# A change to a kernel

A Trainium2 kernel in raw Bass. Each change is traced through the code before it is run; then its result is given, and at the end why.

## The inputs

From the reference program:

~~~python
kernel_name = 'mk_vit_tower_d1_tok_img768_r4_92568a'
~~~

The reference program's inputs, by name, type and shape:

~~~text
x: float32 [16, 3, 64, 64]
L0_tok_W0: float32 [64, 48]
L0_tok_b0: float32 [64]
L0_tok_W1: float32 [64, 192]
L0_tok_b1: float32 [64]
L0_tok_W2: float32 [64, 768]
L0_tok_b2: float32 [64]
L0_tok_Wf: float32 [192, 192]
L0_tok_bf: float32 [192]
L0_tok_idx0: int32 [4096]
L0_tok_idx1: int32 [1024]
L0_tok_idx2: int32 [256]
L0_attn_w_inp: float32 [1, 192, 576]
L0_attn_b_inp: float32 [576]
L0_attn_w_out: float32 [1, 192, 192]
L0_attn_b_out: float32 [192]
L0_attn_omega: float32 [16, 16]
L0_ffn_v_w: float32 [192]
L0_ffn_v_b: float32 []
L0_ffn_gate_w: float32 [192, 8]
L0_ffn_gate_b: float32 [8]
L0_ffn_w1: float32 [8, 192, 768]
L0_ffn_b1: float32 [8, 768]
L0_ffn_w2: float32 [8, 768, 192]
L0_ffn_b2: float32 [8, 192]
L0_ffn_out_w: float32 [2, 192]
L0_ffn_out_b: float32 [192]
L0_ffn_bk_scale: float32 [192]
~~~

## The kernel

This version passes the check below. Parts that the changes do not touch are left out, as marked.

~~~python
from contextlib import ExitStack
import numpy as np
import concourse.bass as bass
from concourse import mybir
F32, F32R, BF16 = mybir.dt.float32, mybir.dt.float32r, mybir.dt.bfloat16
U32, I32 = mybir.dt.uint32, mybir.dt.int32
ALU = mybir.AluOpType
ACT = mybir.ActivationFunctionType
AX = mybir.AxisListType.X
P = 128
B, T, D = 16, 256, 192
NT = B * T // P
TJ = T // P
KH = D // 2
EMB = 64
H, DH, NF = 12, 16, 16
HW = NF + 1
VW = DH + 1
GH = 4
NG = H // GH
HC = H // 2
NE, FF = 8, 768
# ... lines 23 to 26 left out
XW = D + EMB
NTILE = (2 * B * T + NE * (TW - 1)) // TW
EPS_F, EPS_LN = 1e-6, 1e-5
UNITS = B
UF = NE * FF // UNITS
UT = UF // P
V_MAX, FEAT_CLAMP = 3.0, 10.0
def upsampling(n_in):
# ... lines 35 to 40 left out
    np.add.at(a, (i0, np.arange(T)), np.float32(1) - w)
    np.add.at(a, (i1, np.arange(T)), w)
    return a
def wait_apart(eng, sem, value):
    eng.wait_ge(sem, value)
    eng.nop(nofuse=True)
def tokens_block(nc, a, keep, c, h_dram, x2_dram, tbl_dram):
# ... lines 48 to 54 stand in the diff
        def borrow(rows, *shape):
            n = int(np.prod(shape))
            at[0] += n
            names = "abcd"[:len(shape)]
            return lent[0:rows, at[0] - n:at[0]].rearrange(f"p ({' '.join(names)}) -> p {' '.join(names)}",
                                                           **dict(zip(names, shape)))
        t2 = borrow(48, B, 2, P)
        fine = borrow(P, B, T)
        r0 = borrow(P, TJ, B, 64)
        t1 = borrow(96, B, 2, 64)
        hs = borrow(P, B, TJ, D)
# ... lines 66 to 70 left out
        w1 = sb("w1", [96, 2, EMB])
        w2 = sb("w2", [48, 16, EMB])
        bias = sb("bias", [P, 3])
        up2 = sb("up2", [P, TJ, 16])
        top = sb("top", [P, B, EMB])
        wf02 = sb("wf02", [P, D])
        wf1 = sb("wf1", [EMB + 1, D])
        o1 = sb("o1", [EMB + 1, B * 64])
        mix = sb("mix", [P, B, D])
        early = mix[:].rearrange("p b d -> p (b d)")[0:KH]
        wqk_t = early[:, 0:4 * (D + 1)].rearrange("p (n d) -> p n d", n=4)
# ... lines 82 to 91 stand in the diff
        const_ready, zeros_ready = sem("ident_ready"), sem("zeros_ready")
        regrouped0, regrouped1, up2_spread = sem("regrouped0"), sem("regrouped1"), sem("up2_spread")
        group_done, group_out = sem("group_done"), [sem("group_out_v"), sem("group_out_a")]
# ... lines 95 to 105 stand in the diff
        def wait_out(eng, *which):
            for par in range(2):
                n = [number[g] for g in which if number[g] % 2 == par]
                if n:
                    eng.wait_ge(group_out[par], max(n) // 2 + 1)
        @block.sync
        def _(sp):
            sp.dma_start(idx[:], a["idx"].bitcast(U32)).then_inc(idx_in, 16)
            for dst, src in ((w2[:], a["w2"]), (w1[:], a["w1"]), (bias[:], a["tok_b"]), (up2[:], a["up2"]),
                             (wf02[0:EMB], a["wf"][0:EMB]), (wf02[EMB:P], a["wf"][2 * EMB:]),
                             (wf1[0:EMB], a["wf"][EMB:2 * EMB]), (wf1[EMB:EMB + 1], a["bf"])):
# ... lines 117 to 140 stand in the diff
                    b = slice(4 * q, 4 * q + 4)
                    wait_out(sp, ("h", 8 * t + 2 * q), ("h", 8 * t + 2 * q + 1))
                    sp.dma_start(h_half[:, b, t], hs[:, b, t]).then_inc(h_out[1 + q if t else 0], 16)
                    if t and q == 1:
                        sp.wait_ge(h_out[0], 16 * (B // 4))
# ... lines 146 to 149 left out
        def _(pool):
# ... lines 151 to 155 left out
            nc.gpsimd.tensor_copy(ident_r[:], made[:]).then_inc(const_ready, 1)
            nc.gpsimd.iota(pad_id[:], [[1, NSLOT // P]], base=0, channel_multiplier=NSLOT // P).then_inc(pad_id_ready, 1)
            pool.wait_ge(idx_in, 16)
            def gather(out, src, col, done):
                pool.indirect_dma_start(out=out, out_offset=None, in_=src,
                                        in_offset=bass.IndirectOffsetOnAxis(ap=idx[:, col:col + 1], axis=0)
                                        ).then_inc(done, 16)
            for j in range(2):
# ... lines 164 to 179 stand in the diff
            g.memset(c["minus_half"][:], -0.5).then_inc(const_made, 1)
            g.iota(c["eight"][:], [[1, NE]], base=0, channel_multiplier=0,
                   allow_small_or_imprecise_dtypes=True).then_inc(const_made, 1)
            g.iota(c["region"][:], [[REGION, NE]], base=0, channel_multiplier=0,
                   allow_small_or_imprecise_dtypes=True).then_inc(const_made, 1)
# ... lines 185 to 187 left out
            half = HC * NF // 2
# ... lines 189 to 192 left out
            g.affine_select(out=block_mask[:], in_=block_mask[:], compare_op=ALU.is_ge, fill=0.0, base=0,
                            pattern=[[-NF, HC], [0, VW]], channel_multiplier=1).then_inc(const_shaped, 1)
# ... lines 195 to 199 left out
            g.affine_select(out=block_mask[:], in_=block_mask[:], compare_op=ALU.is_gt, fill=0.0, base=NF,
                            pattern=[[NF, HC], [0, VW]], channel_multiplier=-1).then_inc(const_cut, 1)
            pool.wait_ge(const_cut, 1)
        @block.tensor
        def _(pe):
            pe.wait_ge(const_ready, 3)
            for n, (what, k) in enumerate(groups):
# ... lines 207 to 209 left out
                if what == "t2":
# ... lines 211 to 215 left out
                elif what == "t1":
# ... lines 217 to 220 left out
                elif what == "p2":
                    wait_out(pe, ("t2", 6), ("t2", 7))
                    pe.wait_ge(params_in, 16 * 8)
                    v = t2.rearrange("q b j (e t) -> q j e b t", e=8)
                    for j in range(16):
                        last = pe.matmul(ps[EMB:P, 0:B * 16], w2[:, j], v[:, j % 2, j // 2], start=j == 0, stop=j == 15)
                elif what == "p1":
                    wait_out(pe, ("t1", 2), ("t1", 3))
                    for j in range(2):
                        last = pe.matmul(ps[0:EMB, :], w1[:, j], t1[:, 8 * k:8 * k + 8, j], start=j == 0, stop=j == 1)
                elif what == "fold":
                    rows = KH + k
                    pe.wait_ge(att_in, 16 * (HC + 7))
                    pe.wait_ge(omega_ready, 1)
                    for m in range(4):
                        last = pe.matmul(ps[0:rows, m * HC * HW:(m + 1) * HC * HW], wqk_t[:, m, k * KH:k * KH + rows],
                                         omega.rearrange("d h f -> d (h f)"), start=True, stop=True)
                elif what == "mix":
                    if k == 0:
                        wait_out(pe, ("p2", 0), ("p1", 0), ("p1", 1))
                        pe.wait_ge(top_in, 16)
                        pe.wait_ge(zeros_ready, 2)
                    for m in range(2):
                        b, cut = 2 * k + m, slice(m * D, (m + 1) * D)
                        pe.matmul(ps[0:EMB, cut], top[:, b], wf02[:], start=True, stop=True)
                        last = pe.matmul(ps[EMB:P, cut], o1[:, b * 64:(b + 1) * 64], wf1[:], start=True, stop=True)
                elif what == "t0":
# ... lines 248 to 251 left out
                    for m in range(4):
                        last = pe.transpose(ps[0:EMB, m * P:(m + 1) * P], r0[:, t, 4 * n4 + m], ident[:])
                else:
                    t, n2 = k // 8, k % 8
                    if k == 0:
                        pe.wait_ge(up1_in, 16)
                    wait_out(pe, ("t0", 4 * t + n2 // 2), ("mix", n2))
                    for m in range(2):
# ... lines 260 to 274 stand in the diff
                    t, half = k // 4, slice(8 * par, 8 * par + 8)
                    if t == 0:
                        eng.wait_ge(params_in, 16 * 8)
                        copy(r0[:, par, :, 48:], up2[:, par].unsqueeze(1).broadcast_to([P, B, 16])).then_inc(up2_spread, 1)
                    eng.wait_ge(got0[t], 16 * 16)
                    copy(r0[:, t, half, 0:48].rearrange("p b (j e) -> p b j e", e=3),
                         g0[:, t].rearrange("p j (b e) -> p b j e", e=3)[:, half]).then_inc(regrouped0, 1)
                eng.wait_ge(group_done, n + 1)
                if what == "t2":
                    ins = copy(t2[:, 2 * k:2 * k + 2].rearrange("q b j p -> q (b j p)"), ps[0:48, :])
                elif what == "t1":
                    ins = copy(t1[:, 4 * k:4 * k + 4].rearrange("q b j p -> q (b j p)"), ps[0:96, :])
                elif what == "p2":
                    eng.wait_ge(params_in, 16 * 8)
                    eng.wait_ge(zeros_ready, 1)
                    ins = add_bias(top[EMB:P, :, 48:], ps[EMB:P, 0:B * 16].rearrange("e (b t) -> e b t", b=B), bias[EMB:P, 2:3])
                elif what == "p1":
                    eng.wait_ge(params_in, 16 * 8)
                    ins = add_bias(o1[0:EMB, k * 512:(k + 1) * 512], ps[0:EMB, :], bias[0:EMB, 1:2])
                elif what == "fold":
                    ins = scale(c["wqkv"][0:KH + k, k, 0:2 * H * HW], ps[0:KH + k, 0:2 * H * HW], float(DH) ** -0.25)
                elif what == "mix":
                    ins = copy(mix[:, 2 * k:2 * k + 2].rearrange("p b d -> p (b d)"), ps[:, 0:2 * D])
                elif what == "t0":
                    t, n4 = k // 4, k % 4
# ... lines 300 to 346 stand in the diff
    CF = HC * NF
    CV = HC * VW
# ... lines 349 to 354 stand in the diff
        eps_col, eight, region, minus_half, entry = (c[n] for n in ("eps_col", "eight", "region", "minus_half", "entry"))
        wqkv, w_out, w_gate, h_out = c["wqkv"], c["w_out"], c["w_gate"], c["h_out"]
        hb = c["hb"]
        stats, mv, rstd1 = sb("stats", [P, TJ, 6]), sb("mv", [P, TJ, 2]), sb("rstd1", [P, TJ])
        var_eps = {n: sb("var_eps_" + n, [P, TJ]) for n in ("rstd1_ready", "rstd2_ready")}
        xn = sb("xn", [P, TJ, D])
        xn_t = sb("xn_t", [KH + 1, 2, T])
        top = sb("top", [P, 2 * H])
        top_k = sb("top_k", [P, 1])
        shift = sb("shift", [P, 2 * H])
        feat = [sb(f"feat{j}", [P, 2 * H, NF]) for j in range(TJ)]
        split = [sb(f"split{j}", [P, 2 * H, 3, NF], F32R) for j in range(TJ)]
        values = sb("values", [P, 2, TJ * H + 1, VW])
# ... lines 368 to 373 left out
        den = sb("den", [P, TJ * H])
        att = sb("att", [P, TJ, D])
        att_t = sb("att_t", [KH + 1, 2, T])
        stats2, mv2, rstd2 = sb("stats2", [P, TJ, 6]), sb("mv2", [P, TJ, 2]), sb("rstd2", [P, TJ])
        xn2 = sb("xn2", [P, TJ, D])
        xn2_t = sb("xn2_t", [KH + 1, 2, T])
# ... lines 380 to 384 left out
        ex_i, row_i = keep["ex_i"], keep["row_i"]
# ... lines 386 to 393 left out
        R = [FA[:, 0:512], FA[:, 512:1024], FB[:, 0:512], FB[:, 512:1024]]
        past = FA[0:1, 512:512 + NTILE * NE].rearrange("p (n e) -> p n e", e=NE)
        S = [ps(f"s{i}", [P, GH, P]) for i in range(2)]
        AB = ps("ab", [P, 512])
        M = ps("misc", [P, 512])
        names = """setup xn_ready xnT_done xnT_out qk_done v_done v_out top_done shift_done
            feat_raw exp_done hi_ready lo_ready qT_done kT_done qf_done qT_out kT_out qf_out state_done state_out
# ... lines 401 to 407 stand in the diff
        SPARE = 4 * P - 2 * VW
        def sched(eng, emit):
            emit(0, True, False, False, False)
            emit(1, True, True, False, False)
            emit(2, True, True, True, False)
            emit(3, True, True, True, True)
            with eng.Fori(4, B - 1) as i:
# ... lines 415 to 419 left out
        fixed = lambda i: isinstance(i, int)
        known = lambda i: min(i, B) if fixed(i) else i
        @block.sync
        def _(sp):
            def load_h(b):
                sp.dma_start(hb[:, b % 4], h_dram[:, bass.ds(b, 1)].rearrange("p b (j d) -> p (b j) d", j=TJ)
                             ).then_inc(s["h_in"], 16)
            def emit(i, one, two, tail, choice):
                if one and not (fixed(i) and i == B - 1):
                    if not fixed(i) or i >= 3:
# ... lines 430 to 432 left out
                    if fixed(i) and i == 3:
                        for q in range(1, B // 4):
                            sp.wait_ge(h_out[1 + q], 16)
                    load_h(i + 1)
                if one:
# ... lines 438 to 443 stand in the diff
                                 hb[:, (i + 2) % 4]).then_inc(s["h2_stored"], 16)
                    wait_apart(sp, s["xn2_ready"], i - 1)
                    rows = x2_tokens[bass.ds(i - 2, 1)].rearrange("b p j d -> (b p) j d")
                    sp.dma_start(rows[:, :, 0:D], xn2[:]).then_inc(s["x2_stored"], 16)
                    sp.dma_start(rows[:, :, D:XW], xn2[:, :, P:D]).then_inc(s["x2_stored"], 16)
# ... lines 449 to 452 left out
        def _(pool):
            g = nc.gpsimd
            g.memset(values[:, :, 0:TJ * H, DH:VW], 1.0).then_inc(s["setup"], 1)
            g.memset(values[:, :, TJ * H:], 0.0).then_inc(s["setup"], 1)
            pool.wait_ge(s["setup"], 2)
            g.memset(xn_t[KH:KH + 1], 1.0).then_inc(s["setup"], 1)
            pool.wait_ge(s["setup"], 3)
            g.memset(att_t[KH:KH + 1], 1.0).then_inc(s["setup"], 1)
            pool.wait_ge(s["setup"], 4)
            g.memset(xn2_t[KH:KH + 1], 1.0).then_inc(s["setup"], 1)
            pool.wait_ge(s["setup"], 5)
            def rstd(ready, b, mv, out, sem_name, count):
                wait_apart(pool, s[sem_name], count)
                g.tensor_scalar(var_eps[ready][:], mv[:, :, 1], EPS_LN, None, ALU.add).then_inc(s[ready], 1)
                pool.wait_ge(s[ready], 2 * b + 1)
                g.tensor_tensor(out[:], var_eps[ready][:], minus_half[:], ALU.pow).then_inc(s[ready], 1)
            def low_part(i, j):
                wait_apart(pool, s["hi_ready"], 4 * i + 2 * j + 2)
                for n, c in ((0, 1), (1, 2)):
                    own = slice(n * H, (n + 1) * H)
                    g.tensor_tensor(split[j][:, own, c], feat[j][:, own], split[j][:, own, 0].bitcast(F32), ALU.subtract
                                    ).then_inc(s["lo_ready"], 1)
            rstd("rstd1_ready", 0, mv, rstd1, "norm_step", 4)
            for n in range(3):
                g.memset(sums[n], 0.0).then_inc(s["table_set"], 1)
            g.iota(tile_no, [[1, NTILE]], base=0, channel_multiplier=0,
                   allow_small_or_imprecise_dtypes=True).then_inc(s["table_set"], 1)
            def store_slots(j):
                for k in range(2):
                    pool.indirect_dma_start(
                        out=tbl_dram, in_=entry[:, k, j], in_offset=None,
# ... lines 484 to 489 stand in the diff
                if choice:
                    if not fixed(i) or i >= 4:
                        pool.wait_ge(s["scattered"], 64 * (i - 3))
                    wait_apart(pool, s["rows_ready"], 3 * (i - 2))
# ... lines 494 to 498 left out
                if one:
                    low_part(i, 0)
                    wait_apart(pool, s["high"], i + 1)
                    v = lambda c: w2s[:, bass.ds(i, 1), :, c * D:(c + 1) * D].rearrange("k u f d -> k (u f) d")
                    g.tensor_tensor(v(1), raw[:], v(0).bitcast(F32), ALU.subtract).then_inc(s["low"], 1)
# ... lines 504 to 509 stand in the diff
            first = AB[:, o:o + 2 * VW].rearrange("p (n v) -> p n v", v=VW)
            part, seg, col = first.ap
            return bass.AP(tensor=first.tensor, offset=first.offset, ap=[part, (SPARE - o, 2), seg, col])
        @block.tensor
        def _(pe):
            pe.wait_ge(s["setup"], 5)
            pe.wait_ge(s["cleared"], 1)
            def turn(dst, src, n=KH):
                for c in range(2):
                    for j in range(TJ):
                        last = pe.transpose(dst[0:KH, c * T + j * P:c * T + (j + 1) * P],
                                            src[:, j, c * KH:(c + 1) * KH], ident[:])
                return last
            def emit(i, one, two, tail, choice):
                b = i - 1
                def score(n):
# ... lines 526 to 529 left out
                    if not (fixed(i) and i == 1) or n >= 2:
# ... lines 531 to 542 left out
                def average(n):
                    j, g = n // NG, n % NG
                    if n == 0:
                        if not fixed(i) or i >= 2:
# ... lines 547 to 550 left out
                    for r in range(GH):
                        h = j * H + g * GH + r
                        own_and_zeros = values[:, (i + 1) % 2, h:TJ * H + 1:TJ * H - h]
# ... lines 554 to 557 left out
                def qk(j):
                    for c in range(2):
                        last = pe.matmul(R[1 - j][:, 0:2 * H * HW], xn_t[0:KH + c, c, j * P:(j + 1) * P],
                                         wqkv[0:KH + c, c, 0:2 * H * HW], start=c == 0, stop=c == 1)
# ... lines 562 to 714 left out
                if one:
# ... lines 716 to 720 left out
                    for c in range(2):
                        last = pe.matmul(M[0:CF, c * CV:(c + 1) * CV], feat[0][:, H + c * HC:H + (c + 1) * HC].rearrange("p h f -> p (h f)"),
                                         values[:, i % 2, c * HC:(c + 1) * HC].rearrange("p h v -> p (h v)"),
# ... lines 724 to 729 left out
            last.then_inc(s["count_done"], 1)
        @block.scalar
        def _(act):
            def emit(i, one, two, tail, choice):
                b = i - 1
                def features(j):
# ... lines 736 to 739 left out
                    if not (fixed(i) and i == 0):
# ... lines 741 to 743 left out
                    for n, at in ((0, slice(0, 3, 2)), (1, slice(0, 2))):
                        own = slice(n * H, (n + 1) * H)
                        act.copy(split[j][:, own, at], feat[j][:, own].unsqueeze(2).broadcast_to([P, H, 2, NF])
                                 ).then_inc(s["hi_ready"], 1)
                def keys_out(j):
# ... lines 749 to 751 left out
                    act.copy(kf_t[:, :, j * P:(j + 1) * P], FB[0:CF, 0:NP * P].rearrange("p (n t) -> p n t", n=NP)
                             ).then_inc(s["kT_out"], 1)
                def queries_out(j):
# ... lines 755 to 757 left out
                    for r in range(2):
                        last = act.activation(qb_t[:, :, j, r], FA[0:CF, 0:NP * P].rearrange("p (n t) -> p n t", n=NP),
                                              ACT.Copy, scale=own_head[:, r:r + 1])
# ... lines 761 to 764 left out
                if tail:
                    act.wait_ge(s["attT_done"], i - 1)
                    act.copy(att_t[0:KH].rearrange("d c t -> d (c t)"), R[2][0:KH]).then_inc(s["attT_out"], 1)
                if fixed(i) and i == B + 1:
                    ratio(i - 3)
                if one:
                    act.wait_ge(s["xnT_done"], i + 1)
# ... lines 772 to 777 stand in the diff
                    features(0)
                if tail:
                    act.wait_ge(s["xn2T_done"], i - 1)
                    act.copy(xn2_t[0:KH].rearrange("d c t -> d (c t)"), R[3][0:KH]).then_inc(s["xn2T_out"], 1)
                if one:
# ... lines 783 to 786 left out
                if tail and not (fixed(i) and i == B):
                    ratio(i - 2)
                if one:
# ... lines 790 to 793 left out
                    act.copy(qf_t[:], FA[0:CF, NP * P:(NP + 2) * P].rearrange("p (c t) -> p c t", c=2)).then_inc(s["qf_out"], 1)
            sched(act, emit)
        @block.vector
        def _(dve):
            v = nc.vector
            v.memset(count[:], 0.0).then_inc(s["cleared"], 1)
            def norm_stats(src, stats, mv, sem_name, b):
                for j in range(TJ):
                    v.bn_stats(stats[:, j], src[:, j]).then_inc(s[sem_name], 1)
# ... lines 803 to 805 left out
            def norm_apply(src, mv, rstd, dst, sem_name, done, rstd_ready, b):
                dve.wait_ge(s[rstd_ready], 2 * (b + 1))
                for j in range(TJ):
                    v.tensor_scalar(dst[:, j], src[:, j], mv[:, j, 0:1], rstd[:, j:j + 1], ALU.subtract, ALU.mult
# ... lines 810 to 815 left out
            def apply1(b):
                if not (fixed(b) and b == 0):
# ... lines 818 to 820 left out
            def feature_scores(i, j):
                sc = R[1 - j][:, 0:2 * H * HW].rearrange("p (h f) -> p h f", f=HW)
                n = 8 * i + 4 * j
                dve.wait_ge(s["qk_done"], TJ * i + j + 1)
                v.tensor_reduce(top[:], sc[:, :, 0:NF], AX, ALU.max).then_inc(s["top_done"], 1)
                dve.wait_ge(s["top_done"], n + 1)
                v.tensor_reduce(top_k[:], top[:, H:], AX, ALU.max).then_inc(s["top_done"], 1)
                v.tensor_tensor(shift[:, 0:H], sc[:, 0:H, NF], top[:, 0:H], ALU.add).then_inc(s["top_done"], 1)
                dve.wait_ge(s["top_done"], n + 3)
                v.tensor_scalar(shift[:, H:], sc[:, H:, NF], top_k[:, 0:1], None, ALU.add).then_inc(s["top_done"], 1)
# ... lines 831 to 834 left out
                v.tensor_tensor(feat[j][:], sc[:, :, 0:NF], bc(shift[:], NF), ALU.subtract).then_inc(s["shift_done"], 1)
            def mask(i, n):
                dve.wait_ge(s["s_done"], 6 * (i - 1) + n + 1)
                if not (fixed(i) and i == 1) or n >= 2:
                    dve.wait_ge(s["av_done"], 6 * (i - 1) + n - 1)
                v.tensor_tensor(masked[n % 2], S[n % 2][:], causal[:].unsqueeze(1).broadcast_to([P, GH, P]), ALU.mult
                                ).then_inc(s["s_out"], 1)
            def emit(i, one, two, tail, choice):
                more = one and not (fixed(i) and i == B - 1)
                if fixed(i) and i == B:
# ... lines 845 to 858 left out
                if fixed(i) and i == B + 1:
# ... lines 860 to 874 left out
                if one:
# ... lines 876 to 879 left out
                    norm2(i - 2)
                if one:
                    feature_scores(i, 1)
                if two:
                    mask(i, 3)
                if more:
                    stats1(i + 1)
                if tail:
                    top_two(i - 2)
                if two:
                    mask(i, 4)
                if two:
                    mask(i, 5)
                if tail:
# ... lines 894 to 898 left out
            def take_state(b):
                dve.wait_ge(s["state_done"], b + 1)
                if not fixed(b) or b >= 1:
                    dve.wait_ge(s["av_done"], 6 * (b - 1) + 2)
                v.tensor_tensor(state[:], M[0:CF, 0:2 * CV].rearrange("p (c x) -> p c x", c=2),
                                block_mask[:].rearrange("p h v -> p (h v)").unsqueeze(1).broadcast_to([CF, 2, CV]),
                                ALU.mult).then_inc(s["state_out"], 1)
            def normalise(b):
                ab = AB[:].rearrange("p (j x) -> p j x", j=TJ)[:, :, 0:H * VW].rearrange("p j (h v) -> p j h v", v=VW)
# ... lines 908 to 910 left out
                v.tensor_scalar(by_j, ab[:, :, :, DH], EPS_F * NF, None, ALU.add).then_inc(s["att_step"], 1)
# ... lines 912 to 914 left out
                if not fixed(b) or b >= 1:
                    dve.wait_ge(s["attT_done"], b)
                v.tensor_tensor(att[:].rearrange("p j (h d) -> p j h d", d=DH), ab[:, :, :, 0:DH],
                                by_j.unsqueeze(3).broadcast_to([P, TJ, H, DH]), ALU.mult
                                ).then_inc(s["att_ready"], 1)
            def project(b):
                h2 = hb[:, b % 4] if fixed(b) else hb[:, (b + 4) % 4]
                dve.wait_ge(s["proj_done"], b + 1)
                v.tensor_tensor(h2, h2, R[2][:, 0:TJ * D].rearrange("p (j d) -> p j d", j=TJ), ALU.add
# ... lines 924 to 926 left out
            def norm2(b):
                h2 = hb[:, b % 4] if fixed(b) else hb[:, (b + 4) % 4]
                if not fixed(b) or b >= 1:
# ... lines 930 to 933 left out
            def top_two(b):
# ... lines 935 to 941 left out
                v.tensor_tensor(gap[:], best[:, :, 1], best[:, :, 0], ALU.subtract).then_inc(s["gap_ready"], 1)
                v.tensor_scalar(pot[:, bass.ds(b, 1)].rearrange("p b j -> p (b j)"), lg[:, :, NE], -V_MAX, V_MAX,
                                ALU.max, ALU.min).then_inc(s["logit_out"], 1)
            def choose(b):
# ... lines 946 to 950 left out
                v.tensor_tensor(chosen[:], pick[:, 0], pick[:, 1], ALU.add).then_inc(s["chosen_ready"], 1)
            def place(b):
                n = 4 * b
                dve.wait_ge(s["prefix_done"], b + 1)
                v.tensor_tensor(slot_e[:], M[:, 0:TJ * NE].rearrange("p (j e) -> p j e", j=TJ),
                                region[:].unsqueeze(1).broadcast_to([P, TJ, NE]), ALU.add).then_inc(s["slots_ready"], 1)
                v.tensor_tensor(count[:], count[:], chosen[:], ALU.add).then_inc(s["counted"], 1)
                wait_apart(dve, s["prob_ready"], b + 1)
                v.tensor_scalar(total[:], prob[:], 1.0, None, ALU.add).then_inc(s["place_step"], 1)
# ... lines 960 to 967 left out
                v.tensor_reduce(slot_f[:], sel[:], AX, ALU.add).then_inc(s["place_step"], 1)
# ... lines 969 to 972 left out
                v.tensor_tensor(entry[:, 1, :, 1], prob[:], entry[:, 0, :, 1], ALU.mult).then_inc(s["rows_ready"], 1)
# ... lines 974 to 977 left out
            def then(ins):
                n_step[0] += 1
                ins.then_inc(s["table_step"], 1)
                dve.wait_ge(s["table_step"], n_step[0])
            dve.wait_ge(s["table_set"], 4)
            dve.wait_ge(s["count_done"], 1)
# ... lines 984 to 996 left out
            v.tensor_copy(ex_i[:], ex_f).then_inc(s["table_ready"], 1)
# ... lines 998 to 1001 left out
            v.tensor_copy(row_i[:], row_f).then_inc(s["table_ready"], 1)
def experts_block(nc, a, keep, x2_dram, tbl_dram, out, v_dram, run_dram):
    ident_r, pot, ex_i, row_i = keep["ident_r"], keep["pot"], keep["ex_i"], keep["row_i"]
# ... lines 1005 to 1009 left out
    YR, XR, TR = 4, 4, 16
# ... lines 1011 to 1015 left out
    with ExitStack() as ctx:
        sb = lambda n, s, d=F32: ctx.enter_context(nc.sbuf_tensor("e_" + n, s, d))
        ps = lambda n, s: ctx.enter_context(nc.psum_tensor("e_" + n, s, F32))
        sem = lambda n: ctx.enter_context(nc.semaphore(n))
        w1h, w1l, w1s = (keep[n][:].rearrange("p (e u) f -> p e (u f)", e=NE) for n in ("w1h", "w1l", "w1s"))
        w2s = keep["w2s"][:].rearrange("p (e u) f d -> p e (u f) d", e=NE)
# ... lines 1022 to 1027 left out
        at = [0]
# ... lines 1029 to 1053 left out
        raw_b2, scale, spec_bias = y[:, 1, 0], y[:, 1, 1], y[:, 2, 0]
# ... lines 1055 to 1070 left out
        s = {n: sem("f_" + n) for n in names}
        tag_in = [sem(f"f_tag_in{n}") for n in range(TR)]
        x_in = [sem(f"f_x_in{k}") for k in range(XR)]
# ... lines 1074 to 1076 left out
        def _(sp):
            for i in range(NTILE):
                if i == 2:
# ... lines 1080 to 1087 left out
                    sp.dma_start(scale, a["bk_scale"].broadcast_to([P, D])).then_inc(s["spec_w_in"], 16)
# ... lines 1089 to 1106 left out
                sp.dma_start(tag[:, i % TR], tbl_dram[bass.ds(at, TW)].rearrange("(j p) c -> p j c", j=2)).then_inc(tag_in[i % TR], 16)
        @block.gpsimd
        def _(pool):
# ... lines 1110 to 1113 left out
            g.tensor_tensor(row_of[:], ident[:, 0:NE], ident[:, 32:32 + NE], ALU.add).then_inc(s["row_of_ready"], 1)
# ... lines 1115 to 1122 left out
            def add_spectrum(n):
                pool.wait_ge(s["spec_ready"], n + 1)
                for k in range(0, KP, KP // 2):
                    at = n * KP + k
                    pool.dma_start(out_rows[:, at * D:(at + KP // 2) * D], spec[:, k:k + KP // 2].rearrange("p k d -> p (k d)"),
                                   accum_op=ALU.add).then_inc(s["added"], 16)
# ... lines 1129 to 1131 left out
            for i in range(NTILE):
# ... lines 1133 to 1143 left out
                for j in range(2):
                    pool.indirect_dma_start(out=out, in_=y[:, i % YR, j], in_offset=None,
                                            out_offset=bass.IndirectOffsetOnAxis(ap=tag[:, i % TR, j, 0:1].bitcast(U32), axis=0),
                                            compute_op=ALU.add).then_inc(s["y_out"], 16)
# ... lines 1148 to 1212 left out
        def _(act):
# ... lines 1214 to 1216 left out
            act.copy(pot_t, Y[0:NT, 0, 0:P]).then_inc(s["pot_ready"], 1)
            def high(i):
                act.wait_ge(s["x_turned"], i + 1)
                act.copy(xh[:], XT[:]).then_inc(s["x_high"], 1)
            high(0)
            act.wait_ge(s["bias_in"], 16)
            def emit(i, front, back_):
                if front:
# ... lines 1225 to 1227 left out
                    for f in range(FT):
                        act.wait_ge(s["hid_done"], FT * i + f + 1)
                        act.activation(hid[:, f], HID[:, f % 4, f // 4], ACT.Gelu_apprx_tanh,
                                       bias=b1[:, bass.ds(e, 1), f]).then_inc(s["hid_ready"], 1)
# ... lines 1232 to 1249 left out
        def _(dve):
            g = nc.vector
            def low_x(i):
# ... lines 1253 to 1255 left out
                g.tensor_tensor(xl[:], XT[:, 0], xh[:, 0].bitcast(F32), ALU.subtract).then_inc(s["x_low"], 1)
                g.tensor_tensor(xl1[:], XT[:, 1], xh[:, 1].bitcast(F32), ALU.subtract).then_inc(s["x_low"], 1)
            expert = {}
            def stage(i):
# ... lines 1260 to 1262 left out
                for n, w in enumerate((w1h, w1l, w1s)):
                    g.tensor_copy(w1[:, i % 2, n], w[:, bass.ds(e, 1)].rearrange("p e f -> p (e f)").bitcast(F32)).then_inc(s["staged"], 1)
# ... lines 1265 to 1352 left out
            def chain_part(i):
# ... lines 1354 to 1375 left out
                if i == 13:
                    chain_terms()
                    g.tensor_reduce(run[:, :, :, 1], terms, AX, ALU.add).then_inc(s["run_ready"], 1)
# ... lines 1379 to 1393 left out
            g.tensor_tensor(spec_bias, spec_bias, scale, ALU.mult).then_inc(s["b2_step"], 1)
            g.tensor_tensor(w_spec[:], w_spec[:], scale.unsqueeze(1).broadcast_to([P, 2, D]), ALU.mult).then_inc(s["spec_w"], 1)
            dve.wait_ge(s["b2_in"], 32)
            dve.wait_ge(s["b2_step"], 1)
            g.tensor_tensor(raw_b2, raw_b2, spec_bias, ALU.add).then_inc(s["b2_step"], 1)
# ... lines 1399 to 1401 left out
            g.tensor_tensor(b2[32:32 + NE], raw_b2[32:32 + NE], b2[32:32 + NE].bitcast(F32), ALU.subtract).then_inc(s["b2_low"], 1)
            for i in range(NTILE + 1):
                if i < NTILE:
                    for f in range(0, FT, 2):
                        dve.wait_ge(s["hid_high"], 3 * i + f // 2 + 1)
                        g.tensor_tensor(hl[:, f:f + 2].rearrange("p f t -> p (f t)"), hid[:, f:f + 2].rearrange("p f t -> p (f t)"),
                                        hh[:, f:f + 2].rearrange("p f t -> p (f t)").bitcast(F32), ALU.subtract).then_inc(s["hid_low"], 1)
                        if f == 0 and i + 1 < NTILE:
                            low_x(i + 1)
                if i > 0:
                    for j in range(2):
                        dve.wait_ge(s["low_ready"], 2 * (i - 1) + j + 1)
                        own = y[:, (i - 1) % YR, j]
                        g.scalar_tensor_tensor(out=own, in0=Y[:, j, 0:D], scalar=tag[:, (i - 1) % TR, j, 1:2], in1=own,
                                               op0=ALU.mult, op1=ALU.add).then_inc(s["y_ready"], 1)
                if i < NTILE:
                    g.tensor_copy(pick[:], row_of[:, bass.ds(expert[i], 1)].broadcast_to([P, P])).then_inc(s["picked"], 1)
# ... lines 1419 to 1421 left out
def vit_layer(nc, a, out):
# ... lines 1423 to 1426 left out
    with ExitStack() as ctx:
        sb = lambda n, s: ctx.enter_context(nc.sbuf_tensor(n, s, F32))
        ident_r = ctx.enter_context(nc.sbuf_tensor("ident", [P, P], F32R))
        count = ctx.enter_context(nc.sbuf_tensor("count", [P, TJ, NE], BF16))
        pot = sb("pot", [P, B, TJ])
        w1 = {n: ctx.enter_context(nc.sbuf_tensor("x_" + n, [P, UNITS, UF], F32R)) for n in ("w1h", "w1l", "w1s")}
        w2s = ctx.enter_context(nc.sbuf_tensor("x_w2s", [P, UNITS, UT, 2 * D], F32R))
        ex_i, row_i = (ctx.enter_context(nc.sbuf_tensor(n, [1, NTILE], I32)) for n in ("ex_i", "row_i"))
        keep = dict(ident_r=ident_r, count=count, pot=pot, w2s=w2s, ex_i=ex_i, row_i=row_i, **w1)
        with ExitStack() as inner:
            sb = lambda n, s, d=F32: inner.enter_context(nc.sbuf_tensor("c_" + n, s, d))
            c = dict(causal=sb("causal", [P, P], BF16), before=sb("before", [P, P], BF16), ones=sb("ones", [P, P], BF16),
                     block_mask=sb("block_mask", [HC * NF, HC, VW], BF16), own_head=sb("own_head", [HC * NF, 2]),
                     eps_col=sb("eps_col", [P, 1]), eight=sb("eight", [P, NE]), region=sb("region", [P, NE]),
                     minus_half=sb("minus_half", [P, TJ]), entry=sb("entry", [P, 2, TJ, 2]),
                     wqkv=sb("wqkv", [KH + 1, 2, 2 * H * HW + D]), w_out=sb("w_out", [KH + 1, 2, D]),
                     w_gate=sb("w_gate", [KH + 1, 2, NE + 1]), hb=sb("hb", [P, 4, TJ, D]),
                     h_in=inner.enter_context(nc.semaphore("h_in")),
                     h_out=[inner.enter_context(nc.semaphore(f"h_out{n}")) for n in range(1 + B // 4)])
            tokens_block(nc, a, keep, c, h_dram, x2_dram, tbl_dram)
            attention_block(nc, a, keep, c, h_dram, out, x2_dram, tbl_dram)
        experts_block(nc, a, keep, x2_dram, tbl_dram, out, v_dram, run_dram)
def layouts(i):
# ... lines 1450 to 1452 left out
    for n, p in enumerate((1, 2, 4)):
# ... lines 1454 to 1459 left out
    o["w1"] = c(i["L0_tok_W1"].T.reshape(2, KH, EMB).transpose(1, 0, 2))
    o["w2"] = c(i["L0_tok_W2"].T.reshape(16, 48, EMB).transpose(1, 0, 2))
# ... lines 1462 to 1467 left out
    o["wqk_t"] = c(np.concatenate([w.T, b[:, None]], 1)[:2 * D].reshape(4, KH, D + 1).transpose(1, 0, 2))
    def halves(w, b):
        n = w.shape[1]
        return np.concatenate([w.reshape(2, KH, n).transpose(1, 0, 2), np.broadcast_to(b, (1, 2, n))], 0)
    o["wv"] = halves(w[:, 2 * D:], b[2 * D:])
    o["w_out"] = halves(i["L0_attn_w_out"][0], i["L0_attn_b_out"])
    o["w_gate"] = halves(np.concatenate([i["L0_ffn_gate_w"], i["L0_ffn_v_w"][:, None]], 1),
                         np.append(i["L0_ffn_gate_b"], i["L0_ffn_v_b"]))
    o["omega_t"] = c(i["L0_attn_omega"].T)
    o["ew1"] = i["L0_ffn_w1"].transpose(1, 0, 2).reshape(D, UNITS, UF)
    o["ew2"] = i["L0_ffn_w2"].reshape(NE, FF // P, P, D).transpose(2, 0, 1, 3).reshape(P, UNITS, UT, D)
    o["eb1_t"], o["eb2"] = i["L0_ffn_b1"].reshape(NE, FF // P, P).transpose(2, 0, 1), i["L0_ffn_b2"]
    o["out_wb"] = np.concatenate([i["L0_ffn_out_w"], i["L0_ffn_out_b"][None]])
    o["bk_scale"] = i["L0_ffn_bk_scale"].reshape(1, D)
    return {n: c(v) for n, v in o.items()}
# ... lines 1483 to 1489 stand in the diff
    out = nc.dram_tensor("result", (B * T + TW, D), F32, kind="ExternalOutput").ap()
    vit_layer(nc, a, out)
    r = run_bass_kernel_spmd(nc, [{"in_" + n: v for n, v in arrays.items()}], core_ids=[0])
    return r.results[0]["result"][0:B * T].reshape(B, T, D)
~~~

## The check

Each version is built for the chip and then run in the instruction-level simulator with its race detector on. The run must end, and the outputs must be finite and agree with the reference within bounds. A version can fail by a data race, a semaphore race, a deadlock, NaN or inf, wrong values, a read of memory that it has not written, or a refusal by the build. The simulator fills memory that was never written with NaN and refuses most reads of bytes that still belong to an earlier tile.

## Change 1, to the kernel above

~~~diff
--- before.py
+++ after.py
@@ -48,7 +48,7 @@
     with ExitStack() as ctx:
         sb = lambda n, s, d=F32: ctx.enter_context(nc.sbuf_tensor("t_" + n, s, d))
         sem = lambda n: ctx.enter_context(nc.semaphore(n))
-        ident_r, ew1 = keep["ident_r"], keep
+        ident_r = keep["ident_r"]
         ident, made = ident_r[:].bitcast(F32), sb("made", [P, P])
         lent = keep["w2s"][:].rearrange("p n u d -> p (n u d)").bitcast(F32)
         at = [0]
@@ -82,10 +82,6 @@
         omega = early[:, 4 * (D + 1):4 * (D + 1) + HC * HW].rearrange("p (h f) -> p h f", h=HC)
         omega_sum = early[:, 4 * (D + 1) + HC * HW:4 * (D + 1) + HC * HW + HC]
         pad_id, pads, no_row = sb("pad_id", [P, NSLOT // P], I32), sb("pads", [P, NSLOT // P, 2]), sb("no_row", [P, XW])
-        w1h, w1l, w1s = (ew1[n][:].rearrange("p (e u) f -> p e (u f)", e=NE) for n in ("w1h", "w1l", "w1s"))
-        RING = 4
-        raw = hs.rearrange("p b j d -> p (b j d)").rearrange("p (n r f) -> p n r f", n=2, r=RING)
-        raw_a, raw_b = raw[:, 0], raw[:, 1]
         bank = [ctx.enter_context(nc.psum_tensor(f"tk{i}", [P, 512], F32)) for i in range(8)]
         idx_in, params_in, up1_in, top_in = sem("idx_in"), sem("params_in"), sem("up1_in"), sem("top_in")
         got1, got2, got0 = sem("got1"), sem("got2"), [sem(f"got0_{t}") for t in range(TJ)]
@@ -95,11 +91,10 @@
         att_in, omega_zero, omega_ready = sem("att_in"), sem("omega_zero"), sem("omega_ready")
         const_made, const_shaped, const_cut, eps_ready = sem("const_made"), sem("const_shaped"), sem("const_cut"), sem("eps_ready")
         h_out = c["h_out"]
-        raw_in, w1_high, w1_low = [sem(f"raw_in{n}") for n in range(RING)], sem("w1_high"), sem("w1_low")
         pad_id_ready, pads_ready, pads_out = sem("pad_id_ready"), sem("pads_ready"), sem("pads_out")
         block = ctx.enter_context(nc.Block())
-        groups = [("t2", k) for k in range(8)] + [("t1", k) for k in range(4)] + \
-            [("p2", 0), ("p1", 0), ("p1", 1), ("fold", 0), ("fold", 1)] + [("mix", k) for k in range(8)]
+        groups = [("t2", k) for k in range(8)] + [("fold", 0), ("fold", 1)] + [("t1", k) for k in range(4)] + \
+            [("p2", 0), ("p1", 0), ("p1", 1)] + [("mix", k) for k in range(8)]
         for t in range(TJ):
             groups += [("t0", 4 * t + k) for k in range(4)] + [("h", 8 * t + k) for k in range(8)]
         number = {g: n for n, g in enumerate(groups)}
@@ -117,24 +112,16 @@
                 sp.dma_start(dst, src).then_inc(params_in, 16)
             sp.dma_start(top[0:EMB], a["w0_b0"].unsqueeze(1).broadcast_to([EMB, B, EMB])).then_inc(top_in, 16)
             sp.dma_start(fine[EMB:P], a["up1"].unsqueeze(1).broadcast_to([EMB, B, T])).then_inc(up1_in, 16)
+            sp.wait_ge(omega_zero, 1)
+            for h in range(HC):
+                sp.dma_start(omega[h * NF:(h + 1) * NF, h, 0:NF], a["omega_t"]).then_inc(att_in, 16)
+            sp.dma_start(wqk_t, a["wqk_t"]).then_inc(att_in, 16)
+            for dst, src in ((c["wqkv"][:, :, 2 * H * HW:], a["wv"]), (c["w_out"][:], a["w_out"]), (c["w_gate"][:], a["w_gate"])):
+                for rows in (slice(0, KH), slice(KH, KH + 1)):
+                    sp.dma_start(dst[rows], src[rows]).then_inc(att_in, 16)
             sp.wait_ge(pads_ready, 3)
             sp.dma_start(tbl_dram.rearrange("(p n) c -> p (n c)", p=P), pads[:].rearrange("p n c -> p (n c)")).then_inc(pads_out, 16)
             sp.dma_start(x2_dram[B * T:].rearrange("(j p) c -> p j c", j=2), no_row[:].unsqueeze(1).broadcast_to([P, 2, XW])).then_inc(pads_out, 16)
-            of_expert = lambda rows, e: a["ew1"][rows, 2 * e:2 * e + 2].rearrange("k u f -> k (u f)")
-            for e in range(NE):
-                if e == RING:
-                    sp.wait_ge(omega_zero, 1)
-                    for h in range(HC):
-                        sp.dma_start(omega[h * NF:(h + 1) * NF, h, 0:NF], a["omega_t"]).then_inc(att_in, 16)
-                    sp.dma_start(wqk_t, a["wqk_t"]).then_inc(att_in, 16)
-                    for dst, src in ((c["wqkv"][:, :, 2 * H * HW:], a["wv"]), (c["w_out"][:], a["w_out"]), (c["w_gate"][:], a["w_gate"])):
-                        for rows in (slice(0, KH), slice(KH, KH + 1)):
-                            sp.dma_start(dst[rows], src[rows]).then_inc(att_in, 16)
-                if e >= RING:
-                    sp.wait_ge(w1_low, 2 * (e - RING + 1))
-                sp.dma_start(raw_a[:, e % RING], of_expert(slice(0, P), e)).then_inc(raw_in[e % RING], 16)
-                for r in (0, EMB):
-                    sp.dma_start(raw_b[r:r + EMB, e % RING], of_expert(slice(P, D), e)).then_inc(raw_in[e % RING], 16)
             h_half = h_dram.rearrange("p b (j d) -> p b j d", j=TJ)
             for t in range(TJ):
                 for q in range(B // 4):
@@ -164,16 +151,12 @@
                 gather(g2[:, j].rearrange("p b q -> p (b q)"), a["x2"], 40 + j, got2)
             pool.wait_ge(const_ready, 3)
             pool.wait_ge(pad_id_ready, 1)
-            nc.gpsimd.memset(top[EMB:P], 0.0).then_inc(zeros_ready, 1)
-            pool.wait_ge(zeros_ready, 1)
-            nc.gpsimd.memset(o1[EMB:EMB + 1], 1.0).then_inc(zeros_ready, 1)
             for j in range(8):
                 gather(g1[:, j].rearrange("p b q -> p (b q)"), a["x1"], 32 + j, got1)
             for t in range(TJ):
                 for j in range(16):
                     gather(g0[:, t, j], a["x0"], t * 16 + j, got0[t])
             g = nc.gpsimd
-            pool.wait_ge(zeros_ready, 2)
             shaped = [c[n] for n in ("causal", "before", "ones", "block_mask", "own_head")]
             for tile in shaped:
                 g.memset(tile[:], 1.0).then_inc(const_made, 1)
@@ -260,15 +243,14 @@
                         b = 2 * n2 + m
                         last = pe.matmul(ps[:, m * D:(m + 1) * D], fine[:, b, t * P:(t + 1) * P], mix[:, b], start=True, stop=True)
                 last.then_inc(group_done, 1)
-        weights_before = {("t1", 0): (0,), ("t1", 1): (0,), ("p2", 0): range(1, NE), ("p1", 0): range(1, NE)}
-        def copy_out(eng, par, copy, add_bias, scale, weights):
+        def copy_out(eng, par, copy, add_bias, scale, sum_omega):
             for n, (what, k) in enumerate(groups):
                 if n % 2 != par:
                     continue
                 ps = bank[n % 8]
-                for e in weights_before.get((what, k), ()):
-                    weights(e)
-                if what == "t1" and k == par and par == 0:
+                if what == "fold" and k == 0:
+                    sum_omega()
+                if what == "t1" and k == 0:
                     eng.wait_ge(got1, 16 * 8)
                     copy(r1[:], g1[:].rearrange("p j b q -> p b j q")).then_inc(regrouped1, 1)
                 if what == "t0" and k % 4 == (par - number[("t0", k - k % 4)]) % 2:
@@ -300,47 +282,35 @@
                     ins = copy(fine[0:EMB, 4 * n4:4 * n4 + 4, t * P:(t + 1) * P], ps[0:EMB, :].rearrange("q (b p) -> q b p", b=4))
                 else:
                     t, n2 = k // 8, k % 8
-                    if k < 2:
-                        eng.wait_ge(w1_low, 2 * NE)
                     ins = copy(hs[:, 2 * n2:2 * n2 + 2, t], ps[:, 0:2 * D].rearrange("p (b d) -> p b d", b=2))
                 ins.then_inc(group_out[par], 1)
         @block.vector
         def _(dve):
             dve.memset(omega, 0.0).then_inc(omega_zero, 1)
+            dve.memset(top[EMB:P], 0.0).then_inc(zeros_ready, 1)
+            dve.memset(o1[EMB:EMB + 1], 1.0).then_inc(zeros_ready, 1)
             dve.wait_ge(pad_id_ready, 1)
             dve.tensor_scalar(pads[:, :, 0].bitcast(I32), pad_id[:], TW - 1, B * T, ALU.bitwise_and, ALU.bitwise_or).then_inc(pads_ready, 1)
             dve.memset(pads[:, :, 1], 0.0).then_inc(pads_ready, 1)
             dve.memset(no_row[:], 0.0).then_inc(pads_ready, 1)
             dve.memset(c["eps_col"][:], EPS_F).then_inc(eps_ready, 1)
-            def low_parts(e):
-                dve.wait_ge(w1_high, 2 * e + 1)
-                dve.tensor_tensor(w1l[:, e], raw_a[:, e % RING], w1h[:, e].bitcast(F32), ALU.subtract).then_inc(w1_low, 1)
-                dve.wait_ge(w1_high, 2 * e + 2)
-                dve.tensor_tensor(w1s[EMB:P, e], raw_b[EMB:P, e % RING], w1s[EMB:P, e].bitcast(F32), ALU.subtract
-                                  ).then_inc(w1_low, 1)
-            def low_and_omega(e):
-                low_parts(e)
-                if e == NE - 1:
-                    dve.wait_ge(att_in, 16 * (HC + 7))
-                    dve.tensor_reduce(omega_sum, omega[:, :, 0:NF], AX, ALU.add).then_inc(omega_zero, 1)
-                    dve.wait_ge(omega_zero, 2)
-                    dve.tensor_scalar(omega[:, :, NF], omega_sum, 0.5, None, ALU.mult).then_inc(omega_ready, 1)
+            def sum_omega():
+                dve.wait_ge(att_in, 16 * (HC + 7))
+                dve.tensor_reduce(omega_sum, omega[:, :, 0:NF], AX, ALU.add).then_inc(omega_zero, 1)
+                dve.wait_ge(omega_zero, 2)
+                dve.tensor_scalar(omega[:, :, NF], omega_sum, 0.5, None, ALU.mult).then_inc(omega_ready, 1)
             copy_out(dve, 0, lambda o, i: dve.tensor_copy(o, i),
                      lambda o, i, s: dve.tensor_scalar(o, i, s, None, ALU.add),
-                     lambda o, i, f: dve.tensor_scalar(o, i, f, None, ALU.mult), low_and_omega)
+                     lambda o, i, f: dve.tensor_scalar(o, i, f, None, ALU.mult), sum_omega)
         @block.scalar
         def _(act):
-            def high_parts(e):
-                act.wait_ge(raw_in[e % RING], 48 * (e // RING + 1))
-                act.copy(w1h[:, e], raw_a[:, e % RING]).then_inc(w1_high, 1)
-                act.copy(w1s[:, e], raw_b[:, e % RING]).then_inc(w1_high, 1)
             copy_out(act, 1, lambda o, i: act.copy(o, i),
                      lambda o, i, s: act.activation(o, i, ACT.Identity, bias=s),
-                     lambda o, i, f: act.mul(o, i, f), high_parts)
+                     lambda o, i, f: act.mul(o, i, f), None)
 def attention_block(nc, a, keep, c, h_dram, out, x2_dram, tbl_dram):
     ident_r, count, pot = keep["ident_r"], keep["count"], keep["pot"]
     ident = ident_r[:].bitcast(F32)
-    w2s = keep["w2s"]
+    w2s, w1h, w1l, w1s = (keep[n] for n in ("w2s", "w1h", "w1l", "w1s"))
     out_tokens = out[0:B * T].rearrange("(b j p) d -> b p j d", j=TJ, p=P)
     x2_tokens = x2_dram[0:B * T].rearrange("(b j p) d -> b p j d", j=TJ, p=P)
     NP = H // 2
@@ -349,6 +319,7 @@
     with ExitStack() as ctx:
         sb = lambda n, s, d=F32: ctx.enter_context(nc.sbuf_tensor("a_" + n, s, d))
         raw = sb("raw", [P, UT, D])
+        raw1 = sb("raw1", [P, 2, UF])
         ps = lambda n, s: ctx.enter_context(nc.psum_tensor("a_" + n, s, F32))
         sem = lambda n: ctx.enter_context(nc.semaphore(n))
         causal, before, ones, block_mask, own_head = (c[n] for n in ("causal", "before", "ones", "block_mask", "own_head"))
@@ -401,7 +372,7 @@
             s_done s_out av_done att_ready attT_done attT_out proj_done h2_ready xn2_ready xn2T_done xn2T_out logit_done
             logit_out found gap_ready prob_ready picked chosen_ready counted slots_ready prefix_done place_step rows_ready
             scattered h2_stored x2_stored cleared tail rstd1_ready rstd2_ready norm_step att_step
-            raw_in high low table_set count_done table_step table_ready""".split()
+            raw_in high low raw1_in high1 low1 table_set count_done table_step table_ready""".split()
         s = {n: sem("b_" + n) for n in names}
         s["h_in"] = c["h_in"]
         block = ctx.enter_context(nc.Block())
@@ -438,6 +409,12 @@
                     if not (fixed(i) and i == 0):
                         wait_apart(sp, s["low"], i)
                     sp.dma_start(raw[:], a["ew2"][:, bass.ds(i, 1)].rearrange("k u f d -> k (u f) d")).then_inc(s["raw_in"], 16)
+                    if not (fixed(i) and i == 0):
+                        wait_apart(sp, s["low1"], 2 * i)
+                    of_unit = lambda rows: a["ew1"][rows, bass.ds(i, 1)].rearrange("k u f -> k (u f)")
+                    sp.dma_start(raw1[:, 0], of_unit(slice(0, P))).then_inc(s["raw1_in"], 16)
+                    for r in (0, EMB):
+                        sp.dma_start(raw1[r:r + EMB, 1], of_unit(slice(P, D))).then_inc(s["raw1_in"], 16)
                 if tail:
                     wait_apart(sp, s["h2_ready"], i - 1)
                     sp.dma_start(out_tokens[bass.ds(i - 2, 1)].rearrange("b p j d -> (b p) j d"),
@@ -484,6 +461,7 @@
                         out_offset=bass.IndirectOffsetOnAxis(ap=slot[:, k, j:j + 1], axis=0)
                     ).then_inc(s["scattered"], 16)
             def emit(i, one, two, tail, choice):
+                unit = lambda w: w[:, bass.ds(i, 1)].rearrange("k u f -> k (u f)")
                 late = fixed(i) and i >= B and tail
                 if late:
                     rstd("rstd2_ready", i - 2, mv2, rstd2, "tail", 5 * (i - 2) + 4)
@@ -504,6 +482,12 @@
                     if not (fixed(i) and i == B - 1):
                         rstd("rstd1_ready", i + 1, mv, rstd1, "norm_step", 5 * (i + 1) + 4)
                     low_part(i, 1)
+                    wait_apart(pool, s["high1"], 2 * i + 2)
+                    g.tensor_tensor(unit(w1l), raw1[:, 0], unit(w1h).bitcast(F32), ALU.subtract).then_inc(s["low1"], 1)
+                    pool.wait_ge(s["low1"], 2 * i + 1)
+                    g.tensor_tensor(unit(w1s)[EMB:P], raw1[EMB:P, 1], unit(w1s)[EMB:P].bitcast(F32), ALU.subtract
+                                    ).then_inc(s["low1"], 1)
+                    pool.wait_ge(s["low1"], 2 * i + 2)
             sched(pool, emit)
             pool.wait_ge(s["scattered"], 16 * 4 * B)
         def beside(o):
@@ -772,6 +756,9 @@
                     act.copy(xn_t[0:KH].rearrange("d c t -> d (c t)"), R[0][0:KH]).then_inc(s["xnT_out"], 1)
                     act.wait_ge(s["raw_in"], 16 * (i + 1))
                     act.copy(w2s[:, bass.ds(i, 1), :, 0:D].rearrange("k u f d -> k (u f) d"), raw[:]).then_inc(s["high"], 1)
+                    act.wait_ge(s["raw1_in"], 48 * (i + 1))
+                    for n, w in enumerate((w1h, w1s)):
+                        act.copy(w[:, bass.ds(i, 1)].rearrange("k u f -> k (u f)"), raw1[:, n]).then_inc(s["high1"], 1)
                     act.wait_ge(s["v_done"], i + 1)
                     act.copy(values[:, i % 2, 0:TJ * H, 0:DH], R[3][:, 0:TJ * D].rearrange("p (h d) -> p h d", d=DH)
                              ).then_inc(s["v_out"], 1)
@@ -1483,7 +1470,7 @@
 def kernel(**inputs):
     import concourse.bacc as bacc
     from concourse.bass_utils import run_bass_kernel_spmd
-    nc = bacc.Bacc("TRN2", target_bir_lowering=False, num_devices=1, dynamic_dma_scratch_size=8192)
+    nc = bacc.Bacc("TRN2", target_bir_lowering=False, num_devices=1, dynamic_dma_scratch_size=4096)
     arrays = layouts({n: np.asarray(v) for n, v in inputs.items()})
     a = {n: nc.dram_tensor("in_" + n, v.shape, mybir.dt.from_np(v.dtype), kind="ExternalInput").ap()
          for n, v in arrays.items()}
~~~

### Trace

1. Hunks in order.
 - Tokens: the `ew1`, `w1h/w1l/w1s`, `RING` and `raw_a/raw_b` aliases on `hs` go, as do semaphores `raw_in{n}`, `w1_high`, `w1_low`.
 - `groups`: the two folds move to numbers 8 and 9.
 - sync: the `att_in` loads move up; the w1 ring loads go.
 - gpsimd: the `top`/`o1` memsets and the `zeros_ready` waits go; DVE takes the memsets.
 - `copy_out`: `sum_omega` runs at fold 0; the `w1_low` wait before `hs` goes.
 - Attention: `raw1` [128,2,384]; semaphores `raw1_in`, `high1`, `low1`; three loads on sync, two copies on ACT, two subtractions on Pool per unit.
 - `kernel`: `dynamic_dma_scratch_size` goes from 8192 to 4096.

2. Group numbers. t2 is 0–7, fold 8–9, t1 10–13, p2 14, p1 15–16, mix 17–24, t0 from 25. The total before mix stays 17, so the parity test of t0 and h is unchanged. Fold 0 is even, so DVE (`par` 0) calls `sum_omega`. ACT meets only fold 1 of the folds, where `k == 0` is false, so its `None` is never called. t1 0 is number 10, DVE again, and it does the `r1` regroup exactly once. `wait_out` computes from `number`, so p2, p1 and mix waits follow the new order. The general PE bank wait is in lines left out.

3. Does fold at number 8 deadlock? PE waits for `att_in` 16*(HC+7) = 208 and `omega_ready` 1. The loads count 6 omega + 1 `wqk_t` + 6 = 13, and 13*16 = 208. Sync needs only `omega_zero` 1, given by the first DVE instruction, before `pads_ready`. DVE, after copies 0, 2, 4, 6, waits 208, reduces (`omega_zero` 2), waits 2, scales, and signals `omega_ready`. Nothing in that chain waits on fold, so no cycle appears.

4. Memory of fold. `wqk_t` and `omega` sit in `mix[0:KH]`. The first writer of `mix` proper is mix 0, number 17, after `group_done` 18. TensorE matmuls complete in program order (the Trainium skill's TensorE page), so fold's reads are finished by then. DVE's own omega work precedes `omega_ready`, which PE waited for. The ACT mix copy is therefore also ordered behind it. Fold rows go to `wqkv` columns below 2*H*HW; the DMA writes the columns above.

5. `zeros_ready`. DVE clears `top[EMB:P]` (+1), then sets `o1[EMB:EMB+1]` (+1). Both start at partition 64 in SBUF. p2 is on DVE and waits for 1 before `add_bias`, the first increment of one in-order queue; VectorE is strict FIFO. PE mix waits for 2. The `top` DMA covers rows 0:64 and p1 writes `o1[0:EMB]`, so rows are disjoint. Pool's removed wait for 2 guarded only its own memsets; the later Pool instructions shown touch constants.

6. Removed `w1_low` wait before `hs`. It protected raw weights in `hs`; no ring load remains, so there is no reader left to protect. Borrow offsets: 4096+4096+2048+2048 = 12288, and `hs` takes 6144, ending at 18432 = 16*3*384 floats of `w2s`. `w1*` are separate tensors and no printed line borrows them.

7. New per-unit pipe, trip 0. Sync issues three loads, 48 on `raw1_in`. ACT waits 48*(0+1) and copies to `w1h` and `w1s`, `high1` = 2. Pool waits 2, writes `w1l`, waits `low1` 1, then rewrites `w1s[64:128]` in place, waits 2. Trip 7: sync waits `low1` 14, ACT `raw1_in` 384, Pool `high1` 16, leaving `low1` 16. Trip 15: sync 30, ACT 768, Pool 32. All sixteen units pass through `one`.

8. Are these waits sound? Sync reloads `raw1` only after both Pool reads, and Pool ran after both ACT reads, so the reuse is ordered. The three loads share one semaphore, but 48(i+1) is the full sum and the next trio is held by `low1`, so a partial count cannot satisfy it. Pool waits for both ACT copies before its in-place write. The two `w1s` operands share the same start and step.

9. Could the longer loop of waits close a cycle? ACT in trip i needs `raw1(i)`, hence Pool's end of trip i-1. That needs `low_part(i-1,1)`, fed by ACT trip i-1, and `rstd1` for i, fed by DVE `stats1(i)` in trip i-1. That needs h of batch i; sync calls `load_h(i)` in trip i-1, ahead of the raw loads. Sync's tail stores in trip i now sit behind Pool trip i-1. DVE in trip i-1 handles `norm2(i-3)`, which can need only stores of older batches, made in sync trip i-2 or earlier. The exact `norm2` wait is left out, but no printed wait points forward.

10. Values. `raw1[:,1]` holds rows 128..191 twice, in partitions 0–63 and 64–127. `w1s` gets the high part in both halves, then raw minus high in the upper half; `w1l` gets raw minus high for the first 128 rows. This is the removed computation, cut into 384-column units: two units equal one expert's 768 columns, as `(e u) f -> p e (u f)` reads them.

11. Operands. Pool reads and writes SBUF only; the F32R result with a bitcast input and a `bass.ds(i, 1)` index matches `v(1)` in form and is legal elementwise work. Each Pool operand starts at partition 0 or 64. `keep["w1h"]` has shape [P, UNITS, UF], so `k u f -> k (u f)` gives 384 against 384 in `raw1`.

12. Space. `raw1` adds 2*384*4 = 3072 bytes per partition in attention; the scratch gives back 4096 if counted per partition. Does the smaller scratch hold the descriptors? The printed gathers use 128 contiguous rows each. The Trainium skill describes the rings but states no minimum for this builder argument, so this remains the open point; no printed line shows an overflow. Semaphores: six leave tokens, three enter attention.

13. Weighing. No fault was met. The riskiest new access is the reload of `raw1` while Pool may still read it, closed by `wait_apart(sp, s["low1"], 2 * i)`; the in-place `w1s` write is closed by `wait_apart(pool, s["high1"], 2 * i + 2)`. The forecast is a pass, with a small remaining risk in the reduced scratch and in lines left out.

Verdict before the run: it passes the check (chance of passing: 82 in 100).

### Result

The version failed with a data race.

~~~text
RaceCondition: Serialization hazard (Pool instruction with Q7 core 4 reading SBUF partitions 64-79 then Pool instruction with Q7 core 0 reading SBUF partitions 64-79): the earlier instruction completes at semaphore $176 >= 64 and engine Pool has only waited for $176 >= 0 when the current instruction issues; two Q7 cores both reading, or both writing, the same 16 SBUF partitions at the same time can corrupt data and hang the Pool engine (seen on trn2 hardware). Make the Pool engine wait for the earlier instruction's completion before it issues the current one.
Earlier instruction:
I-957 :  PL DMACopy out=[dt.float32@tbl_dram_set:[[2, 35072], [1, 2]]] in=[dt.float32@c_entry_set+6:[[8, 128], [1, 2]], dt.uint32@a_slot_set+3:[[4, 128], [1, 1]], R[Pool_last_index_955]] queue=qPoolDynamic mode=Copy oob_is_err=True cce_op=AluOpType.bypass single_packet=False ant_dge_precooked=False  update:S[b_scattered]+=16
Current instruction:
I-978 :  PL TensorTensor wait:S[b_low1]>=7 out=[dt.float32r@x_w1s_set+394368:[[6144, 64], [1, 384]]] in=[dt.float32@a_raw1_set+49536:[[768, 64], [1, 384]], dt.float32@x_w1s_set+394368:[[6144, 64], [1, 384]]] op=AluOpType.subtract  update:S[b_low1]++1
~~~

## Trying a fix

The earlier line is a scatter of `store_slots`: it reads `entry` and `slot` on partitions 0-127, so Q7 core 4 serves 64-79. The current line is the subtraction into `unit(w1s)[EMB:P]`, added by the change. It starts at partition 64, so core 0 serves 64-79. Its wait `low1` >= 7 is 2*3+1, hence trip 3, the first with `choice`. Four scatters of 16 make `scattered` 64; the only in-trip wait, 64 * (i - 3), begins at trip 4 and counts only older trips. A repair must count this trip's scatters too: 64 * (i - 2) before the subtraction. All printed Pool code after `if one:` issues no scatter, so placing it beside the `high1` wait covers them. `w1l` and `low_part` start at partition 0; the final `low1` wait already separates the next trip's scatters.

~~~diff
--- before.py
+++ after.py
@@ -483,4 +483,6 @@
                         rstd("rstd1_ready", i + 1, mv, rstd1, "norm_step", 5 * (i + 1) + 4)
                     low_part(i, 1)
+                    if choice:
+                        wait_apart(pool, s["scattered"], 64 * (i - 2))
                     wait_apart(pool, s["high1"], 2 * i + 2)
                     g.tensor_tensor(unit(w1l), raw1[:, 0], unit(w1h).bitcast(F32), ALU.subtract).then_inc(s["low1"], 1)
~~~

Trip 3 now waits for 64 and trip 15 for 832, each the exact total of scatters issued so far, so no scatter is open when core 0 reads partitions 64-79. The scatters are issued earlier on Pool and need nothing later from it, so no cycle arises. Their next increments follow the wait in Pool order. No memory is added. The remaining risks are the left-out scatter placement and a fault hidden in later trips or in the reduced scratch. Chance of passing: 84 in 100.

The patched version passed the check.

The run confirms that waiting for 64 * (i - 2) closes the reported pair; it was not run on a chip. The patch cures the fault in the simulator's check. It gives up the overlap of a trip's scatters with the `w1l` and `w1s` subtractions and with later Pool work; only the `w1s` subtraction needed the wait. The same subtraction could go to DVE, as `low_parts` had it. "The only in-trip wait" is only the printed one: lines 494 to 498 are left out, and so are the `store_slots` calls behind "the exact total".

## Why change 1 failed

The rule that decides is the one that the message applies: in a Pool compute instruction the Q7 cores are counted from the operand's start partition, and two cores must not both read, or both write, the same 16 partitions at once. Before the change DVE did this subtraction in `low_parts`, so no printed Pool compute instruction started at partition 64 beside outstanding scatters. The message reports corruption and Pool hangs on trn2 hardware, so the hazard is not only a simulator rule; this kernel was not run on a chip.

The trace in hindsight. Step 11 went wrong. It noted "Each Pool operand starts at partition 0 or 64" and took that as legality, without asking which core serves partition 64 in each case. Steps 7 and 8 checked the new Pool instruction only against ACT, sync and its `w1l` neighbour; no step visited the scatters still outstanding on Pool.

The calls of `store_slots` are left out, but its `indirect_dma_start` and the late `scattered` wait in `emit` are printed. The attention setup gives a hint as well: each Pool memset at `KH` has a wait before and after it, and the change itself brackets the offset subtraction with `low1` waits.

Step 13 therefore ranked the wrong access: `wait_apart(pool, s["high1"], 2 * i + 2)` orders the data from ACT but not Pool's own scatter. The patched version keeps that wait and adds the one on `scattered`. The sums in steps 3, 6 and 7 recount correctly.

To carry over. When a Pool instruction is added, list the Pool instructions before and after it, indirect DMAs included, in which another Q7 core reads, or another core writes, the same 16 partitions that it reads or writes; a different start partition is the sign. For each pair, check that a Pool wait or an explicit Pool drain puts the completion of the first before the issue of the second. A wait on a later compute instruction that all the cores ran also covers earlier compute instructions, as the `w1l` wait covers `low_part`; it does not cover a DMA that is still outstanding. A wait on the semaphore of an immediate predecessor that is a compute instruction does not cover an outstanding scatter.
